# Attention pipeline: two-deep input tile loaded one step ahead, row-max work regrouped over the slots, full step template for the rolled loop, ordering of the normalisation scratch

A Trainium2 kernel in raw Bass, reviewed for correctness before it was run.

## The reference

~~~python
import numpy as np
import jax
import jax.numpy as jnp
def _softmax(x, axis=-1):
    return jax.nn.softmax(x, axis=axis)
def _gelu(x):
    return jax.nn.gelu(x, approximate=True)
def _silu(x):
    return jax.nn.silu(x)
def _sigmoid(x):
    return jax.nn.sigmoid(x)
def _layernorm(x, axis=-1, eps=1e-05):
    m = jnp.mean(x, axis=axis, keepdims=True)
    v = jnp.var(x, axis=axis, keepdims=True)
    return (x - m) / jnp.sqrt(v + eps)
def _scatter_add(tgt, idx, src, axis=0):
    return tgt.at[idx].add(src)
def _segment_sum(src, seg, n):
    return jax.ops.segment_sum(src, seg, n)
kernel_name = 'mk_early_fusion_d1_tok_img4096_r4_e42c46'
def setup_inputs(seed: int=0):
    np.random.seed(seed)
    _w = jnp.asarray
    def _rec_inputs():
        import jax
        import jax.numpy as jnp
        _rk = jax.random.key(seed)
        x = -0.0064186 + 0.999588 * jax.random.normal(jax.random.fold_in(_rk, 1), (32, 128, 64, 2), jnp.float32)
        txt = 0.000163725 + 0.02 * jax.random.normal(jax.random.fold_in(_rk, 2), (32, 77, 1024), jnp.float32)
        return (x, txt)
    x, txt = _rec_inputs()
    def _L0_tok_setup():
        import jax, jax.numpy as jnp
        import numpy as np
        import math
        H, N, C, L_VAL = (128, 64, 1, 1024)
        EPS = 1e-07
        def _reciprocal(x, epsilon):
            xc = jnp.conj(x)
            return xc / (x * xc + epsilon)
        key = jax.random.key(seed)
        k1, k2, k3 = jax.random.split(key, 3)
        log_dt = math.log(0.001) + jax.random.uniform(k1, (H,), dtype=jnp.float32) * (math.log(0.1) - math.log(0.001))
        log_dt = jnp.tile(log_dt[:, None], (1, 2))
        lam_im = jax.random.normal(k2, (N,), dtype=jnp.float32)
        Lambda = jnp.stack([-0.5 * jnp.ones((N,), jnp.float32), lam_im], axis=-1)
        W = jax.random.normal(k3, (C, H, N, 2), dtype=jnp.float32)
        return {'log_dt': log_dt, 'Lambda': Lambda, 'W': W, 'L': L_VAL}
    _L0_tok_all = _L0_tok_setup()
    _L0_tok_in = {k: v for k, v in _L0_tok_all.items() if k in ('log_dt', 'Lambda')}
    del _L0_tok_all
    def _L0_attn_setup():
        import jax, jax.numpy as jnp
        import numpy as np
        B, S, D = (2, 512, 1024)
        NH, NKV = (32, 8)
        HD = D // NH
        NREP = NH // NKV
        SCALE = HD ** (-0.5)
        key = jax.random.key(seed)
        kx, kq, kk, kv, ko = jax.random.split(key, 5)
        s = 0.02
        return {'x': jax.random.normal(kx, (B, S, D), dtype=jnp.float32), 'wq': jax.random.normal(kq, (D, NH * HD), dtype=jnp.float32) * s, 'wk': jax.random.normal(kk, (D, NKV * HD), dtype=jnp.float32) * s, 'wv': jax.random.normal(kv, (D, NKV * HD), dtype=jnp.float32) * s, 'wo': jax.random.normal(ko, (NH * HD, D), dtype=jnp.float32) * s}
    _L0_attn_all = _L0_attn_setup()
    _L0_attn_in = {k: v for k, v in _L0_attn_all.items() if k in ('wq', 'wk', 'wv', 'wo')}
    del _L0_attn_all
    def _L0_ffn_setup():
        import math
        import jax, jax.numpy as jnp
        import numpy as np
        SCALING = 16.0 / 32.0
        def real_fourier_orthogonal_multiply(c):
            n = c.shape[-1]
            sqrt_n = math.sqrt(n)
            pair_scale = math.sqrt(n / 2.0)
            max_f = (n - 1) // 2
            work = c.astype(jnp.float32)
            dc = (work[..., 0] * sqrt_n)[..., None].astype(jnp.complex64)
            cos = work[..., 1:1 + 2 * max_f:2] * pair_scale
            sin = work[..., 2:2 + 2 * max_f:2] * pair_scale
            mid = (cos - 1j * sin).astype(jnp.complex64)
            parts = [dc, mid]
            if n % 2 == 0:
                parts.append((work[..., -1] * sqrt_n)[..., None].astype(jnp.complex64))
            spectrum = jnp.concatenate(parts, axis=-1)
            return jnp.fft.irfft(spectrum, n=n, axis=-1).astype(c.dtype)
        key = jax.random.key(seed)
        ks = jax.random.split(key, 9)
        B, S, D_in, D_out, R0, R1, E = (4, 512, 1024, 1024, 32, 8, 3)
        x = jax.random.normal(ks[0], (B, S, D_in), dtype=jnp.float32)
        W_base = jax.random.normal(ks[1], (D_out, D_in), dtype=jnp.float32) * 0.02
        b_base = jax.random.normal(ks[2], (D_out,), dtype=jnp.float32) * 0.02
        enc0 = jax.random.normal(ks[3], (R0, D_in), dtype=jnp.float32) * 0.02
        enc1 = jax.random.normal(ks[4], (R1, D_in), dtype=jnp.float32) * 0.02
        coefs0 = jax.random.normal(ks[5], (E, D_out, R0), dtype=jnp.float32) * 0.02
        coefs1 = jax.random.normal(ks[6], (E, D_out, R1), dtype=jnp.float32) * 0.02
        mask0 = jax.random.randint(ks[7], (E, D_out, R0), 0, 2).astype(bool)
        mask1 = jax.random.randint(ks[8], (E, D_out, R1), 0, 2).astype(bool)
        return dict(x=x, W_base=W_base, b_base=b_base, enc0=enc0, enc1=enc1, coefs0=coefs0, coefs1=coefs1, mask0=mask0, mask1=mask1)
    _L0_ffn_all = _L0_ffn_setup()
    _L0_ffn_in = {k: v for k, v in _L0_ffn_all.items() if k in ('W_base', 'b_base', 'enc0', 'enc1', 'coefs0', 'coefs1', 'mask0', 'mask1')}
    del _L0_ffn_all
    return {'x': x, 'txt': txt, 'L0_tok_log_dt': _L0_tok_in['log_dt'], 'L0_tok_Lambda': _L0_tok_in['Lambda'], 'L0_attn_wq': _L0_attn_in['wq'], 'L0_attn_wk': _L0_attn_in['wk'], 'L0_attn_wv': _L0_attn_in['wv'], 'L0_attn_wo': _L0_attn_in['wo'], 'L0_ffn_W_base': _L0_ffn_in['W_base'], 'L0_ffn_b_base': _L0_ffn_in['b_base'], 'L0_ffn_enc0': _L0_ffn_in['enc0'], 'L0_ffn_enc1': _L0_ffn_in['enc1'], 'L0_ffn_coefs0': _L0_ffn_in['coefs0'], 'L0_ffn_coefs1': _L0_ffn_in['coefs1'], 'L0_ffn_mask0': _L0_ffn_in['mask0'], 'L0_ffn_mask1': _L0_ffn_in['mask1']}
def reference(x, txt, L0_tok_log_dt, L0_tok_Lambda, L0_attn_wq, L0_attn_wk, L0_attn_wv, L0_attn_wo, L0_ffn_W_base, L0_ffn_b_base, L0_ffn_enc0, L0_ffn_enc1, L0_ffn_coefs0, L0_ffn_coefs1, L0_ffn_mask0, L0_ffn_mask1):
    import jax
    import jax.numpy as jnp
    def _L0_tok_ref(log_dt, Lambda, W, L):
        import jax, jax.numpy as jnp
        import numpy as np
        import math
        H, N, C, L_VAL = (128, 64, 1, 1024)
        EPS = 1e-07
        def _reciprocal(x, epsilon):
            xc = jnp.conj(x)
            return xc / (x * xc + epsilon)
        Lam = Lambda[:, 0] + 1j * Lambda[:, 1]
        Wc = W[..., 0] + 1j * W[..., 1]
        dt = jnp.exp(log_dt)
        dt_Lambda = dt[:, None, 0] * Lambda[None, :, 0] + 1j * (dt[:, None, 1] * Lambda[None, :, 1])
        pos = jnp.arange(L, dtype=jnp.float32)
        gt0 = (Lam.real > 0).astype(dt_Lambda.real.dtype)
        P_max = jax.lax.stop_gradient(dt_Lambda * (gt0 * (L - 1)))
        dt_Lambda_neg = dt_Lambda * (1 - 2 * gt0)
        num = jnp.exp(dt_Lambda_neg) - 1
        den = jnp.exp(dt_Lambda_neg * L) - 1
        Wc = Wc * num * _reciprocal(den * Lam, EPS)
        P = dt_Lambda[..., None] * pos - P_max[..., None]
        K = jnp.einsum('chn,hnl->chl', Wc, jnp.exp(P))
        return K.real.astype(jnp.float32)
    def _L0_attn_ref(x, wq, wk, wv, wo):
        import jax, jax.numpy as jnp
        import numpy as np
        B, S, D = (2, 512, 1024)
        NH, NKV = (32, 8)
        HD = D // NH
        NREP = NH // NKV
        SCALE = HD ** (-0.5)
        b, s, _ = x.shape
        q = (x @ wq).reshape(b, s, NH, HD)
        k = (x @ wk).reshape(b, s, NKV, HD)
        v = (x @ wv).reshape(b, s, NKV, HD)
        k = jnp.repeat(k, NREP, axis=2)
        v = jnp.repeat(v, NREP, axis=2)
        scores = jnp.einsum('bihd,bjhd->bhij', q, k) * SCALE
        causal = jnp.tril(jnp.ones((s, s), dtype=bool))
        scores = jnp.where(causal, scores, jnp.finfo(scores.dtype).min)
        attn = jax.nn.softmax(scores, axis=-1)
        out = jnp.einsum('bhij,bjhd->bihd', attn, v)
        out = out.reshape(b, s, NH * HD)
        return out @ wo
    def _L0_ffn_ref(x, W_base, b_base, enc0, enc1, coefs0, coefs1, mask0, mask1):
        import math
        import jax, jax.numpy as jnp
        import numpy as np
        SCALING = 16.0 / 32.0
        def real_fourier_orthogonal_multiply(c):
            n = c.shape[-1]
            sqrt_n = math.sqrt(n)
            pair_scale = math.sqrt(n / 2.0)
            max_f = (n - 1) // 2
            work = c.astype(jnp.float32)
            dc = (work[..., 0] * sqrt_n)[..., None].astype(jnp.complex64)
            cos = work[..., 1:1 + 2 * max_f:2] * pair_scale
            sin = work[..., 2:2 + 2 * max_f:2] * pair_scale
            mid = (cos - 1j * sin).astype(jnp.complex64)
            parts = [dc, mid]
            if n % 2 == 0:
                parts.append((work[..., -1] * sqrt_n)[..., None].astype(jnp.complex64))
            spectrum = jnp.concatenate(parts, axis=-1)
            return jnp.fft.irfft(spectrum, n=n, axis=-1).astype(c.dtype)
        base = jnp.einsum('bsd,od->bso', x, W_base) + b_base
        e0 = jnp.einsum('bsd,rd->bsr', x, enc0)
        e1 = jnp.einsum('bsd,rd->bsr', x, enc1)
        w0 = coefs0 * mask0.astype(coefs0.dtype)
        w1 = coefs1 * mask1.astype(coefs1.dtype)
        decoded = jnp.einsum('bsr,eor->ebso', e0, w0) + jnp.einsum('bsr,eor->ebso', e1, w1)
        transformed = real_fourier_orthogonal_multiply(decoded)
        update = transformed.sum(axis=0)
        return base + update * SCALING
    h = _L0_tok_ref(L0_tok_log_dt, L0_tok_Lambda, x, 1024)
    h = jnp.concatenate([h, txt], axis=1)
    h = h + _L0_attn_ref(_layernorm(h, axis=-1), L0_attn_wq, L0_attn_wk, L0_attn_wv, L0_attn_wo)
    h = h + _L0_ffn_ref(_layernorm(h, axis=-1), L0_ffn_W_base, L0_ffn_b_base, L0_ffn_enc0, L0_ffn_enc1, L0_ffn_coefs0, L0_ffn_coefs1, L0_ffn_mask0, L0_ffn_mask1)
    return h
_drawn_inputs = setup_inputs
def setup_inputs(seed=0):
    import zlib
    import numpy as np
    out = dict(_drawn_inputs(seed))
    spreads = {}
    factors = {}
    for name, (base, spread) in spreads.items():
        noise = np.random.default_rng([zlib.crc32(name.encode()), seed]).standard_normal(out[name].shape)
        drawn = base * np.exp(spread * noise) if base else spread * noise
        out[name] = jnp.asarray(drawn.astype(out[name].dtype))
    for name, factor in factors.items():
        out[name] = (out[name] * factor).astype(out[name].dtype)
    return out
~~~

## The kernel before

This version deadlocked:

~~~text
DeadlockException: Deadlock detected!
simulate(): machine quiescent with 31 timeline(s) still parked — deadlock:
  core 0 I-15865: parked on DeviceAcquire { device: Engine { engine: DVE, component: WAIT_STAGE }, role: OTHER, parts: DeviceParts { mask: 65535, mode: 0 } }
  core 0 I-1835: parked on SemWait { wait: SyncWait { sync_type: semaphore, id: 139, ant_name: Some("pj_lo"), wait_mode: sem_ge_reg, wait_value: None, wait_reg: Some("SP_tmp_1832") }, receive_overhead_ns: 0 }
  core 0 I-2384: parked on SemWait { wait: SyncWait { sync_type: semaphore, id: 143, ant_name: Some("exp_done"), wait_mode: sem_ge_reg, wait_value: None, wait_reg: Some("Pool_tmp_2381") }, receive_overhead_ns: 8 }
  core 0 I-3412: parked on SemWait { wait: SyncWait { sync_type: semaphore, id: 142, ant_name: Some("st_filled"), wait_mode: sem_ge_reg, wait_value: None, wait_reg: Some("Activation_tmp_3409") }, receive_overhead_ns: 4 }
  core 0 I-5309: parked on SemWait { wait: SyncWait { sync_type: semaphore, id: 147, ant_name: Some("av_done"), wait_mode: sem_ge_reg, wait_value: None, wait_reg: Some("DVE_tmp_5306") }, receive_overhead_ns: 7 }
  core 0 I-5310: parked on DeviceAcquire { device: Engine { engine: DVE, component: WAIT_STAGE }, role: OTHER, parts: DeviceParts { mask: 65535, mode: 0 } }
  core 0 I-9451: parked on DeviceAcquire { device: Engine { engine: PE, component: WAIT_STAGE }, role: OTHER, parts: DeviceParts { mask: 65535, mode: 0 } }
[cut]
~~~

Parts that the change does not touch are left out, as marked.

~~~python
from contextlib import ExitStack
import numpy as np
import concourse.bass as bass
from concourse import mybir
F32 = mybir.dt.float32
F16 = mybir.dt.float16
BF16 = mybir.dt.bfloat16
I32 = mybir.dt.int32
ALU = mybir.AluOpType
ACT = mybir.ActivationFunctionType
AX = mybir.AxisListType
RMAX = bass.bass_isa.ReduceOp.max
P = 128
B = 32
H = 128
N = 64
L = 1024
D = 1024
TXT = 77
S = H + TXT
ROWS = B * S
KC = D // P
NH, NKV, HD = 32, 8, 32
REP = NH // NKV
QW, KW = NH * HD, NKV * HD
R0, R1, E = 32, 8, 3
R = R0 + R1
ROUND = 12582912.0
TWO_PI = 6.283185
LA, LB = 4, L // 4
HC = 8
MROW = 32768.0
STACK = 3 * HD
TOP = {"q": 4.0, "k": 2.0, "o": 8.0, "f": 8.0}
EPS_LN = 1e-5
def wait(eng, sem, value):
    if isinstance(value, int) and value <= 0:
        return
    eng.wait_ge(sem, value)
class Chain:
    def __init__(self, eng, sem):
        self.eng, self.sem, self.base, self.n = eng, sem, 0, 0
    def __call__(self, ins, passed=None):
        ins.then_inc(self.sem, 1)
        self.n += 1
        self.eng.wait_ge(self.sem, self.base + self.n)
        if passed is not None:
            pass_on(self.eng, passed)
def pass_on(eng, passed):
    eng.sem_inc(passed, 1)
def ssm(nc, x, log_dt, lam, hcat):
    NCH = H // HC
    with ExitStack() as ctx:
        sb = lambda n, s, d=F32: ctx.enter_context(nc.sbuf_tensor(n, s, d))
        sem = lambda n: ctx.enter_context(nc.semaphore(n))
# ... lines 56 to 95 left out
        ps = [ctx.enter_context(nc.psum_tensor(f"ps1_{i}", [P, 2, LB], F32)) for i in range(4)]
        pt = [ctx.enter_context(nc.psum_tensor(f"pt1_{i}", [P, 4, P], F32)) for i in range(2)]
# ... lines 98 to 137 left out
        def _(act):
# ... lines 139 to 152 left out
            def results(ch):
                for j in range(HC // 2):
                    n = ch * HC // 2 + j
                    act.wait_ge(mm_done, n + 1)
                    if j == 0 and ch >= 2:
                        act.wait_ge(stored[ch % 2], 16 * LA * (ch // 2))
                    act.copy(ob[:, ch % 2, 2 * j:2 * j + 2, :], ps[n % 4][:]).then_inc(k_read, 1)
            for ch in range(NCH):
                if ch >= 2:
# ... lines 162 to 293 left out
def scale_and_split(nc, ctx, tag, jobs):
    return {k: ctx.enter_context(nc.semaphore(f"{tag}_{k}")) for k in
            ("loaded", "peak", "all_peak", "scale", "hi", "lo", "chain", "made")}
def weight_scales(dve, chain, peak, sc, top):
    chain(dve.tensor_scalar(sc[:, 2:3], peak, 1e-30, None, ALU.max))
    chain(dve.tensor_scalar(sc[:, 3:4].bitcast(I32), sc[:, 2:3].bitcast(I32), 0x7F800000, None, ALU.bitwise_and))
    chain(dve.reciprocal(sc[:, 2:3], sc[:, 3:4]))
    chain(dve.tensor_scalar(sc[:, 0:1], sc[:, 2:3], top, None, ALU.mult))
    chain(dve.tensor_scalar(sc[:, 1:2], sc[:, 3:4], 1.0 / top, None, ALU.mult))
def prep_qkv(nc, wq, wk, wv, qh, ql, kh, kl, qsc, ksc, escale):
    with ExitStack() as ctx:
        sb = lambda n, s, d=F32: ctx.enter_context(nc.sbuf_tensor(n, s, d))
# ... lines 306 to 309 left out
        s_k = ctx.enter_context(nc.semaphore("p2_loaded_k"))
# ... lines 311 to 329 left out
        def _(dve):
            chain = Chain(dve, s["chain"])
            dve.wait_ge(s["loaded"], 16)
            dve.tensor_reduce(peak[:, 0:1], st[0][:].rearrange("p k n -> p (k n)"), AX.X, ALU.max,
                              apply_absolute_value=True).then_inc(s["peak"], 1)
            dve.wait_ge(s_k, 32)
            dve.tensor_reduce(peak[:, 1:2], st[1][:].rearrange("p k n -> p (k n)"), AX.X, ALU.max,
                              apply_absolute_value=True).then_inc(s["peak"], 1)
            for n in range(2):
# ... lines 339 to 343 left out
                for k in range(KC):
                    dve.wait_ge(s["hi"], n * KC + k + 1)
                    dve.scalar_tensor_tensor(lo[n][:, k], st[n][:, k], scs[n][:, 0:1], hi[n][:, k],
                                             ALU.mult, ALU.subtract)
def attention(nc, hcat, acat, qh, ql, kh, kl, escale):
    T = (P, TXT)
    with ExitStack() as ctx:
        sb = lambda n, s, d=F32: ctx.enter_context(nc.sbuf_tensor(n, s, d))
        sem = lambda n: ctx.enter_context(nc.semaphore(n))
        ident = sb("ident3", [P, P])
        ident_bf = sb("ident_bf", [P, P], BF16)
        mask = sb("mask", [P, REP, P], BF16)
        xin = sb("xin", [P, 2, D])
        xth, xtl = sb("xth", [P, 2, KC, S], F16), sb("xtl", [P, 2, KC, S], F16)
        qsh, qsl = sb("qsh", [P, KC, S], F16), sb("qsl", [P, KC, S], F16)
        ksh, ksl = sb("ksh", [P, 2, S], F16), sb("ksl", [P, 2, S], F16)
        vsh, vsl = sb("vsh", [P, 2, NKV, HD + 1], F16), sb("vsl", [P, 2, NKV, HD + 1], F16)
        mh, ml = sb("mh", [NH, S], F16), sb("ml", [NH, S], F16)
        qst = [sb(f"qst{i}", [STACK + 2, NH, S], F16) for i in range(2)]
        kst = [sb(f"kst{i}", [STACK + 2, NKV, S], F16) for i in range(2)]
        vh = [sb(f"vh{i}", [P, 2, NKV, HD + 1], F16) for i in range(2)]
        vl = [sb(f"vl{i}", [P, 2, NKV, HD + 1], F16) for i in range(2)]
        p32 = sb("p32", [P, 2, 3, 2 * S])
        ph = sb("ph", [P, 2, 3, 2 * S], F16)
        pl = sb("pl", [P, 2, 3, 2 * S], F16)
        mx = sb("mx", [P, 2, NH])
        rden = sb("rden", [P, 2, REP])
        ao = sb("ao", [P, 2, 2, D])
        stats = sb("stats", [P, 2, 2, 6])
        mv = sb("mv", [P, 2, 2])
        rs = sb("rs", [P, 4, 2])
        psS = [ctx.enter_context(nc.psum_tensor(f"psS{i}", [P, 512], F32)) for i in range(2)]
        psT = [ctx.enter_context(nc.psum_tensor(f"psT{i}", [P, 512], F32)) for i in range(2)]
        psO = [ctx.enter_context(nc.psum_tensor(f"psO{i}", [P, 2, REP, HD + 1], F32)) for i in range(2)]
        psJ = [ctx.enter_context(nc.psum_tensor(f"psJ{i}", [P, 512], F32)) for i in range(2)]
        passed = sem("passed3")
        pool_c, dve_c, dve_ln, const_ok = sem("pool_c3"), sem("dve_c3"), sem("dve_ln"), sem("const_ok")
        x_in, ln_done = sem("x_in"), sem("ln_done")
        pj_filled, pj_hi, pj_lo = sem("pj_filled"), sem("pj_hi"), sem("pj_lo")
        s_filled, s_read = sem("s_filled"), sem("s_read")
        st_filled, exp_done, masked, hi_done, lo_done = (sem("st_filled"), sem("exp_done"), sem("masked"),
                                                         sem("hi_done"), sem("lo_done"))
        av_done, norm_done, rec_done = sem("av_done"), sem("norm_done"), sem("rec_done")
        q_in = [sem(f"q_in{c}") for c in range(2)]
        k_in = [sem(f"k_in{c}") for c in range(2)]
        m_in, v_in = sem("m_in"), sem("v_in")
        a_out = [sem("a_out0"), sem("a_out1")]
        SLOTS = range(NKV)
        MAXES = [[0], [1], [2], [3], [4, 5], [6], [7], []]
        EXTRA = {0: ("k", 0), 1: ("k", 1), 2: ("v", 0), 3: ("v", 1)}
        def units(has):
            out = []
            for s in SLOTS:
                row = []
                if s == NKV - 1 and has["max"]:
                    row.append(("m", 0))
                if has["qkv"]:
                    row.append(("q", s))
                    if s in EXTRA:
                        row.append(EXTRA[s])
                if s >= 4 and has["ln"]:
                    row.append(("x", s - 4))
                out.append(row)
            return out
        def parts(b):
            return {"att": 0 <= b < B, "last": 0 <= b - 1 < B, "max": 0 <= b + 1 < B, "qkv": 0 <= b + 2 < B, "ln": 0 <= b + 3 < B}
        def count(b):
            return sum(map(len, units(parts(b))))
        FULL = parts(0)
        PER = count(0)
        BEFORE = {b: sum(count(c) for c in range(-3, b)) for b in range(-3, B + 2)}
        def before(b, par):
            return BEFORE[b] if isinstance(b, int) else BEFORE[2] - 2 * PER + b * PER
        def odd(b, par):
            return (BEFORE[b] if isinstance(b, int) else BEFORE[2 + par]) % 2
        def at(rows, kind, n=0):
            return sum(rows, []).index((kind, n))
        def steps(eng, step):
            for b in range(-3, 2):
                step(b, b % 2, parts(b))
            with eng.Fori(1, 14) as i:
                step(i * 2, 0, FULL)
                step(i * 2 + 1, 1, FULL)
            for b in range(28, B + 1):
                step(b, b % 2, parts(b))
        def view(t, slot, k):
            if k < 2:
                return t[:, slot, k, :].rearrange("p (h i) -> p h i", i=S)
            return t[0:TXT, slot, k, 0:REP * TXT].rearrange("p (h i) -> p h i", i=TXT)
        def ps_view(t, k):
            if k < 2:
                return t[:, 0:2 * S].rearrange("p (h i) -> p h i", i=S)
            return t[0:TXT, 0:REP * TXT].rearrange("p (h i) -> p h i", i=TXT)
        def unit_views(kind, n, bank, par):
            ps = psJ[bank]
            if kind == "q":
                return ps[:, 0:S], qsh[:, n, :], qsl[:, n, :]
            if kind == "k":
                return ps[:, 0:S], ksh[:, n, :], ksl[:, n, :]
            if kind == "v":
                r = T[n]
                return (ps[0:r, 0:KW].rearrange("p (g d) -> p g d", d=HD), vsh[0:r, n, :, 0:HD],
                        vsl[0:r, n, :, 0:HD])
            if kind == "m":
                return ps[0:NH, 0:S], mh[:], ml[:]
            t, half = divmod(n, 2)
            cols = slice(t * P, t * P + T[t])
            return (ps[:, 0:4 * T[t]].rearrange("p (c j) -> p c j", j=T[t]),
                    xth[:, 1 - par, 4 * half:4 * half + 4, cols], xtl[:, 1 - par, 4 * half:4 * half + 4, cols])
        def free_place(eng, kind, n, b):
            if kind == "q":
                wait(eng, q_in[n // 4], 16 * 12 * (b + 2))
            if kind == "k":
                wait(eng, k_in[n], 16 * 12 * (b + 2))
            if kind == "v":
                wait(eng, v_in, 32 * (b + 2))
            if kind == "m":
                wait(eng, m_in, 32 * (b + 1))
        block = ctx.enter_context(nc.Block())
        @block.sync
        def _(sp):
# ... lines 465 to 469 left out
            Q_PARTS, K_PARTS = (qsh, qsh, qsl), (ksh, ksl, ksh)
            HALVES = (slice(0, KC // 2), slice(KC // 2, KC))
            def step(b, par, has):
                base = before(b, par)
                rows = units(has)
                early = isinstance(b, int)
                nxt = 1 - par
                if has["max"]:
                    wait(sp, st_filled, 24 * b)
                    pass_on(sp, passed)
                    prev = parts(b - 1) if early else FULL
                    wait(sp, pj_lo, before(b - 1, nxt) + at(units(prev), "q", NKV - 1) + 1)
                    restack(Q_PARTS, qst[nxt], HALVES[1], q_in[1])
                    restack(K_PARTS, kst[nxt], slice(1, 2), k_in[1])
                if has["ln"]:
                    wait(sp, pj_filled, base)
                    pass_on(sp, passed)
                    sp.dma_start(xin[:, 0, :], hcat[bass.ds((b + 3) * S, P), :]).then_inc(x_in, 16)
                    sp.dma_start(xin[0:TXT, 1, :], hcat[bass.ds((b + 3) * S + P, TXT), :]).then_inc(x_in, 16)
                if has["max"]:
                    wait(sp, av_done, 8 * b)
                    pass_on(sp, passed)
                    sp.dma_start(vh[nxt][:], vsh[:]).then_inc(v_in, 16)
                    sp.dma_start(vl[nxt][:], vsl[:]).then_inc(v_in, 16)
                if has["last"]:
                    store(b - 1, nxt)
                if has["qkv"]:
                    wait(sp, pj_lo, base + at(rows, "q", 3) + 1)
                    pass_on(sp, passed)
                    wait(sp, st_filled, 24 * b + 12)
                    restack(Q_PARTS, qst[par], HALVES[0], q_in[0])
                    wait(sp, pj_lo, base + at(rows, "k", 0) + 1)
                    restack(K_PARTS, kst[par], slice(0, 1), k_in[0])
                if has["max"]:
                    wait(sp, pj_lo, base + at(rows, "m") + 1)
                    sp.dma_start(qst[nxt][STACK:STACK + 1, :, :], mh[:]).then_inc(m_in, 16)
                    sp.dma_start(qst[nxt][STACK + 1:STACK + 2, :, :], ml[:]).then_inc(m_in, 16)
            def store(b, par):
                sp.wait_ge(norm_done, 8 * b + 8)
                pass_on(sp, passed)
                sp.dma_start(acat[bass.ds(b * S, P), :], ao[:, par, 0, :]).then_inc(a_out[par], 16)
                sp.dma_start(acat[bass.ds(b * S + P, TXT), :], ao[0:TXT, par, 1, :]).then_inc(a_out[par], 16)
            sp.wait_ge(const_ok, 1)
            steps(sp, step)
            for q in a_out:
                sp.wait_ge(q, 32 * B // 2)
        @block.gpsimd
        def _(pool):
            chain = Chain(pool, pool_c)
            chain(pool.memset(ident[:], 0.0))
            chain(pool.affine_select(out=ident[:], in_=ident[:], compare_op=ALU.not_equal, fill=1.0, base=0,
                                     pattern=[[-1, P]], channel_multiplier=1))
            chain(pool.tensor_copy(ident_bf[:], ident[:]))
            chain(pool.memset(mask[:], 0.0))
            chain(pool.affine_select(out=mask[:], in_=mask[:], compare_op=ALU.is_ge, fill=-1e38, base=0,
                                     pattern=[[0, REP], [-1, P]], channel_multiplier=1))
            for i in range(2):
                chain(pool.memset(kst[i][STACK:STACK + 2], MROW))
            chain(pool.memset(vsh[:], 0.0))
            chain(pool.memset(vsl[:], 0.0))
            chain(pool.memset(vsh[:, :, :, HD:HD + 1], 1.0))
            chain(pool.memset(mv[:], 1.0))
            chain(pool.memset(p32[:, :, 2, :], 0.0))
            pool.memset(xin[:, 1, :], 0.0).then_inc(const_ok, 1)
            def step(b, par, has):
                if not has["att"]:
                    return
                for g in SLOTS:
                    for k in range(3):
                        pool.wait_ge(exp_done, 24 * b + 3 * g + k + 1)
                        pass_on(pool, passed)
                        v = view(p32, g % 2, k)
                        v = v[:, :, 0:P] if k < 2 else v
                        w = v.shape[2]
                        pool.affine_select(out=v, in_=v, compare_op=ALU.is_ge, fill=0.0, base=0,
                                           pattern=[[0, v.shape[1]], [1, w]],
# ... lines 546 to 548 left out
        def _(act):
            act.wait_ge(const_ok, 1)
            def step(b, par, has):
                base, k0 = before(b, par), odd(b, par)
                rows = units(has)
                n = 0
                for g in SLOTS:
                    if has["att"]:
                        for k in range(3):
                            act.wait_ge(st_filled, 24 * b + 3 * g + k + 1)
                            wait(act, lo_done, 24 * b + 3 * (g - 2) + k + 1)
                            act.activation(view(p32, g % 2, k), ps_view(psT[(g + k) % 2], k), ACT.Exp,
                                           scale=(escale[:, 0:1] if k < 2 else escale[0:TXT, 0:1])
                                           ).then_inc(exp_done, 1)
                        wait(act, av_done, 8 * b + g - 1)
                        for k in range(3):
                            act.wait_ge(masked, 24 * b + 3 * g + k + 1)
# ... lines 566 to 572 left out
                        else:
                            act.copy(hi, src).then_inc(pj_hi, 1)
                        n += 1
            steps(act, step)
        @block.vector
        def _(dve):
            dve.wait_ge(const_ok, 1)
            def norm(b, par, g):
                n = 8 * b + g
                if g == 0:
                    wait(dve, a_out[par], 16 * (b - par))
                dve.wait_ge(av_done, n + 1)
                o = psO[g % 2]
                dve.reciprocal(rden[:, 0, :], o[:, 0, :, HD]).then_inc(rec_done, 1)
                dve.reciprocal(rden[0:TXT, 1, :], o[0:TXT, 1, :, HD]).then_inc(rec_done, 1)
                dve.wait_ge(rec_done, 2 * n + 2)
                for t in range(2):
                    r = T[t]
                    dst = ao[0:r, par, t, g * P:(g + 1) * P].rearrange("p (h d) -> p h d", d=HD)
                    ins = dve.tensor_tensor(dst, o[0:r, t, :, 0:HD],
                                            rden[0:r, t, :].unsqueeze(2).broadcast_to([r, REP, HD]), ALU.mult)
                ins.then_inc(norm_done, 1)
            LINKS = 20
            def layer_norm(b, g):
                chain = Chain(dve, dve_ln)
                chain.base = LINKS * (b + 3)
                if g < 2:
                    if g == 0:
                        dve.wait_ge(x_in, 32 * (b + 4))
                    chain.n = 3 * g
                    for h in range(2):
                        chain(dve.bn_stats(stats[0:T[g], g, h, :], xin[0:T[g], g, 512 * h:512 * h + 512]), passed)
                    chain(dve.bn_aggr(mv[0:T[g], g, :], stats[0:T[g], g]))
                elif g == 2:
                    chain.n = 6
                    rsqrt(dve, chain, rs, mv[:, :, 1])
                else:
                    chain.n = 18
                    for t in range(2):
                        r = T[t]
                        dve.tensor_scalar(xin[0:r, t, :], xin[0:r, t, :], mv[0:r, t, 0:1],
                                          rs[0:r, 3, t:t + 1], ALU.subtract, ALU.mult).then_inc(ln_done, 1)
                    dve.sem_inc(dve_ln, 2)
            def take_maxes(b, j, base):
                for k in range(3):
                    dve.wait_ge(s_filled, 24 * (b + 1) + 3 * j + k + 1)
                    if j == 0 and k == 0:
                        wait(dve, pj_filled, base)
                    src = psS[(j + k) % 2]
                    if k == 0:
                        v, dst = src[:].rearrange("p (h i) -> p h i", i=P), mx[:, 0, 4 * j:4 * j + 4]
                    else:
                        v = src[0:TXT, 0:2 * S].rearrange("p (h i) -> p h i", i=S)
                        dst = mx[0:TXT, 1, 4 * j + 2 * k - 2:4 * j + 2 * k]
                    dve.tensor_reduce(dst, v, AX.X, ALU.max).then_inc(s_read, 1)
            def split_unit(b, par, bank, kind, m, count_):
                src, hi, lo = unit_views(kind, m, bank, par)
# ... lines 630 to 634 left out
            def step(b, par, has):
# ... lines 636 to 638 left out
                for g in SLOTS:
                    groups = MAXES[g] if has["max"] else []
                    for j in groups[:1]:
                        take_maxes(b, j, base)
                    if has["att"]:
                        for k in range(3):
                            dve.wait_ge(hi_done, 24 * b + 3 * g + k + 1)
                            dve.tensor_tensor(view(pl, g % 2, k), view(p32, g % 2, k), view(ph, g % 2, k),
                                              ALU.subtract).then_inc(lo_done, 1)
                    if has["att"] and g:
                        norm(b, par, g - 1)
                    if has["last"] and not g:
                        norm(b - 1, 1 - par, NKV - 1)
                    for kind, m in rows[g][:1]:
                        split_unit(b, par, (k0 + n) % 2, kind, m, base + n + 1)
                        n += 1
                    for j in groups[1:]:
                        take_maxes(b, j, base)
                    for kind, m in rows[g][1:]:
                        split_unit(b, par, (k0 + n) % 2, kind, m, base + n + 1)
                        n += 1
                    if has["ln"] and g < 4:
                        layer_norm(b, g)
            steps(dve, step)
        @block.tensor
        def _(pe):
            pe.wait_ge(const_ok, 1)
            def scores(b, par, g, k):
                if g == 0 and k == 0:
                    pe.wait_ge(m_in, 32 * (b + 1))
                K, Q = kst[par], qst[par]
                wait(pe, exp_done, 24 * b + 3 * g + k - 1)
                ps = psT[(g + k) % 2]
                if k < 2:
                    m = pe.matmul(ps[:, 0:2 * S], K[:, g, 0:P], Q[:, 4 * g + 2 * k:4 * g + 2 * k + 2, :],
                                  start=True, stop=True)
                else:
                    m = pe.matmul(ps[0:TXT, 0:REP * TXT], K[:, g, P:S], Q[:, 4 * g:4 * g + 4, P:S],
                                  start=True, stop=True)
                m.then_inc(st_filled, 1)
            def weigh(b, par, g):
                if g == 0:
                    pe.wait_ge(v_in, 32 * (b + 1))
                pe.wait_ge(lo_done, 24 * b + 3 * g + 3)
                wait(pe, norm_done, 8 * b + g - 1)
                o = psO[g % 2]
                VH, VL = vh[par], vl[par]
                for r in range(REP):
                    def blocks(t):
                        v = view(t, g % 2, r // 2)[:, r % 2, :]
                        return v[:, 0:P], v[:, P:S], view(t, g % 2, 2)[:, r, :]
                    (h00, h01, h11), (l00, l01, l11) = blocks(ph), blocks(pl)
                    first = [(h00, VH, 0), (h00, VL, 0), (l00, VH, 0)]
# ... lines 692 to 697 left out
            def score_rows(b, par, j, k):
                pe.wait_ge(q_in[j // 4], 16 * 12 * (b + 1))
                pe.wait_ge(k_in[j // 4], 16 * 12 * (b + 1))
                K, Q = kst[par], qst[par]
                wait(pe, s_read, 24 * b + 3 * j + k - 1)
                ps = psS[(j + k) % 2]
                if k == 0:
                    pe.matmul(ps[:], ident_bf[:], mask[:], start=True, stop=False, skip_group_check=True)
                    for r in range(REP):
                        m = pe.matmul(ps[:, r * P:(r + 1) * P], Q[0:STACK, 4 * j + r, 0:P], K[0:STACK, j, 0:P],
                                      start=False, stop=r == REP - 1, skip_group_check=True)
                else:
                    v = ps[0:TXT, 0:2 * S].rearrange("p (h i) -> p h i", i=S)
                    pe.matmul(v[:, :, P:S], ident_bf[0:TXT, 0:TXT], mask[0:TXT, 0:2, 0:TXT],
                              start=True, stop=False, skip_group_check=True)
                    for r in range(2):
# ... lines 714 to 716 left out
            def unit(kind, n, bank, b, par, ks):
                ps, first, last = psJ[bank], ks[0] == 0, ks[-1] == KC - 1
                if kind in "qk":
                    wh, wl = (qh, ql) if kind == "q" else (kh, kl)
                    c = slice(n * P, (n + 1) * P)
                    for k in ks:
                        pe.matmul(ps[:, 0:S], wh[:, k, c], xth[:, par, k, :], start=k == 0, stop=False)
                        pe.matmul(ps[:, 0:S], wh[:, k, c], xtl[:, par, k, :], start=False, stop=False)
                        m = pe.matmul(ps[:, 0:S], wl[:, k, c], xth[:, par, k, :], start=False, stop=k == KC - 1)
                elif kind == "v":
                    r, c = T[n], slice(n * P, n * P + T[n])
                    for k in ks:
                        pe.matmul(ps[0:r, 0:KW], xth[:, par, k, c], kh[:, k, KW:], start=k == 0, stop=False)
                        pe.matmul(ps[0:r, 0:KW], xth[:, par, k, c], kl[:, k, KW:], start=False, stop=False)
                        m = pe.matmul(ps[0:r, 0:KW], xtl[:, par, k, c], kh[:, k, KW:], start=False,
                                      stop=k == KC - 1)
                elif not last:
                    return
                elif kind == "m":
                    pe.wait_ge(s_read, 24 * (b + 2))
                    pe.transpose(ps[0:NH, 0:P], mx[:, 0, :], ident[:])
                    m = pe.transpose(ps[0:NH, P:S], mx[0:TXT, 1, :], ident[0:TXT, 0:TXT])
                else:
                    t, half = divmod(n, 2)
                    pe.wait_ge(ln_done, 2 * (b + 4))
                    r = T[t]
                    for k in range(4):
                        c = 4 * half + k
                        m = pe.transpose(ps[:, k * r:(k + 1) * r], xin[0:r, t, c * P:(c + 1) * P], ident[0:r, 0:r])
                if last:
                    m.then_inc(pj_filled, 1)
            FRONT, BACK = range(KC // 2), range(KC // 2, KC)
            def step(b, par, has):
                base, k0 = before(b, par), odd(b, par)
                rows = units(has)
                n = 0
                for g in SLOTS:
                    groups = MAXES[g] if has["max"] else []
                    def maxes(which, ks):
                        for j in which:
                            for k in ks:
                                score_rows(b + 1, 1 - par, j, k)
                    def project(which, ks):
                        if which < len(rows[g]):
                            kind, m = rows[g][which]
                            if ks is FRONT:
                                wait(pe, pj_lo, base + max(n + which - 1, 0))
                            unit(kind, m, (k0 + n + which) % 2, b, par, ks)
                    if has["att"]:
                        scores(b, par, g, 0)
                        scores(b, par, g, 1)
                    maxes(groups[:1], (0, 1))
                    project(0, FRONT)
                    if has["att"]:
                        scores(b, par, g, 2)
                    maxes(groups[:1], (2,))
                    project(0, BACK)
                    if has["att"] and g:
                        weigh(b, par, g - 1)
                    if has["last"] and not g:
                        weigh(b - 1, 1 - par, NKV - 1)
                    maxes(groups[1:], (0, 1))
                    project(1, FRONT)
# ... lines 780 to 795 left out
def prep_out(nc, wo, w_base, enc0, enc1, coefs, masks, fourier, woh, wol, wfh, wfl, osc, fsc, ksc):
    HALF = 512
    with ExitStack() as ctx:
        sb = lambda n, s, d=F32: ctx.enter_context(nc.sbuf_tensor(n, s, d))
        sem = lambda n: ctx.enter_context(nc.semaphore(n))
        st = [sb("st_o", [P, KC, D]), sb("st_f", [P, KC, D])]
        wb = sb("wb", [P, KC, D])
        fm = sb("fm", [P, 2, D])
        ident = sb("ident4", [P, P])
        enc = sb("enc", [R, D])
        cf = [sb("cf0", [P, KC, E, R0]), sb("cf1", [P, KC, E, R1])]
# ... lines 807 to 811 left out
        psG = [ctx.enter_context(nc.psum_tensor(f"psG{i}", [P, HALF], F32)) for i in range(2)]
        psW = [ctx.enter_context(nc.psum_tensor(f"psW{i}", [P, HALF], F32)) for i in range(4)]
# ... lines 814 to 909 left out
def output(nc, hcat, acat, bias, out, woh, wol, wfh, wfl, osc, fsc):
    HALF = 512
    NT = -(-ROWS // P)
    LAST = ROWS - P
    NEW = ROWS - (NT - 1) * P
    with ExitStack() as ctx:
        sb = lambda n, s, d=F32: ctx.enter_context(nc.sbuf_tensor(n, s, d))
        sem = lambda n: ctx.enter_context(nc.semaphore(n))
# ... lines 918 to 928 left out
        psT = [ctx.enter_context(nc.psum_tensor(f"ps5T{i}", [P, HALF], F32)) for i in range(4)]
        psO = [ctx.enter_context(nc.psum_tensor(f"ps5O{i}", [P, HALF], F32)) for i in range(2)]
        psF = [ctx.enter_context(nc.psum_tensor(f"ps5F{i}", [P, HALF], F32)) for i in range(2)]
# ... lines 932 to 939 left out
        ln_c, ln_done, hb_done = sem("ln_c"), sem("ln_done5"), sem("hb_done")
        def parts(t):
            return {"o": 0 <= t < NT, "a": 0 <= t + 1 < NT, "f": 0 <= t - 1 < NT}
        def steps(eng, step):
# ... lines 944 to 954 left out
        def _(sp):
            sp.dma_start(bias_sb[:], bias.rearrange("(o d) -> o d", o=1).broadcast_to([P, D])).then_inc(bias_in, 16)
            def load_a(t, par):
                wait(sp, a_filled, 2 * (t - 1))
                pass_on(sp, passed)
                sp.dma_start(a_in[:, par, :], acat[bass.ds(row(t), P), :]).then_inc(a_arr[par], 16)
            def load_h(t, par):
                wait(sp, o_read, 2 * (t - 1))
                pass_on(sp, passed)
                sp.dma_start(h_in[:, par, :], hcat[bass.ds(row(t), P), :]).then_inc(h_arr[par], 16)
            def store(t, par):
                sp.wait_ge(f_read, 2 * t + 2)
# ... lines 967 to 969 left out
                else:
                    sp.dma_start(out[bass.ds(t * P, P), :], y[:, par, :]).then_inc(out_ok[par], 16)
            load_a(0, 0)
            def step(t, par, has):
# ... lines 974 to 984 left out
        def _(pool):
            chain = Chain(pool, pool_c)
            chain(pool.memset(ident[:], 0.0))
            pool.affine_select(out=ident[:], in_=ident[:], compare_op=ALU.not_equal, fill=1.0, base=0,
                               pattern=[[-1, P]], channel_multiplier=1).then_inc(const_ok, 1)
            pool.wait_ge(bias_in, 16)
            def step(t, par, has):
                if has["o"]:
                    pool.wait_ge(o_read, 2 * t + 2)
                    wait(pool, f_read, 2 * (t - 1))
                    pool.tensor_tensor(hb[:, par, :], h2[:], bias_sb[:], ALU.add).then_inc(hb_done, 1)
            steps(pool, step)
# ... lines 997 to 1010 left out
        def _(dve):
# ... lines 1012 to 1017 left out
            LINKS = 15
            def step(t, par, has):
                if has["f"]:
                    split(2 * (t - 1), x_hi, x_lo, xth, xtl, 0)
                if has["o"]:
                    dve.wait_ge(h_arr[par], 8 * (t - par) + 16)
                    wait(dve, hb_done, t)
                    for h in range(2):
                        c = slice(h * HALF, (h + 1) * HALF)
# ... lines 1027 to 1036 left out
                    assert chain.n == LINKS, chain.n
                    wait(dve, x_filled, 2 * t)
                    dve.tensor_scalar(xh[:], h2[:], mv[:, 0:1], rs[:, 3, :], ALU.subtract, ALU.mult).then_inc(ln_done, 1)
                if has["a"]:
                    split(2 * (t + 1), a_hi, a_lo, ath, atl, 2)
# ... lines 1042 to 1052 left out
        def _(pe):
            pe.wait_ge(const_ok, 1)
            def turn(src, first, filled, lo_sem, n):
                for h in range(2):
                    wait(pe, lo_sem, n - 1 + h)
                    for k in range(4):
                        c = (4 * h + k) * P
                        m = pe.transpose(psT[first + h][:, k * P:(k + 1) * P], src[:, c:c + P], ident[:])
                    m.then_inc(filled, 1)
            def project(ps, th, tl, wh, wl, filled):
                for h in range(2):
                    c = slice(h * HALF, (h + 1) * HALF)
# ... lines 1065 to 1069 left out
            def step(t, par, has):
                if has["f"]:
                    pe.wait_ge(ln_done, t)
                    turn(xh, 0, x_filled, x_lo, 2 * (t - 1))
                if has["o"]:
                    pe.wait_ge(a_lo, 2 * t + 2)
                    wait(pe, o_read, 2 * t)
                    project(psO, ath, atl, woh, wol, o_filled)
                if has["a"]:
                    pe.wait_ge(a_arr[1 - par], 8 * (t + 1 - (1 - par)) + 16)
                    turn(a_in[:, 1 - par, :], 2, a_filled, a_lo, 2 * (t + 1))
                if has["f"]:
                    pe.wait_ge(x_lo, 2 * t)
                    wait(pe, f_read, 2 * (t - 1))
                    project(psF, xth, xtl, wfh, wfl, f_filled)
            steps(pe, step)
def build(nc, x, txt, log_dt, lam, wq, wk, wv, wo, w_base, b_base, enc0, enc1, coefs0, coefs1, mask0, mask1,
          fourier, out, hcat, acat):
    with nc.semaphore("txt_in") as txt_in, nc.Block() as block:
        @block.scalar
        def _(act):
            act.dma_start(hcat.rearrange("(c s) d -> c s d", s=S)[:, H:S, :], txt).then_inc(txt_in, 16)
            act.wait_ge(txt_in, 16)
    ssm(nc, x, log_dt, lam, hcat)
    with ExitStack() as ctx:
        sb = lambda n, s, d=F16: ctx.enter_context(nc.sbuf_tensor(n, s, d))
        ksc = sb("ksc", [P, 4], F32)
        with ExitStack() as inner:
            sb3 = lambda n, s, d=F16: inner.enter_context(nc.sbuf_tensor(n, s, d))
# ... lines 1099 to 1117 left out
_INS = ["x", "txt", "L0_tok_log_dt", "L0_tok_Lambda", "L0_attn_wq", "L0_attn_wk", "L0_attn_wv", "L0_attn_wo",
        "L0_ffn_W_base", "L0_ffn_b_base", "L0_ffn_enc0", "L0_ffn_enc1", "L0_ffn_coefs0", "L0_ffn_coefs1",
        "L0_ffn_mask0", "L0_ffn_mask1"]
def kernel(**inputs):
# ... lines 1122 to 1125 left out
    for name in _INS:
# ... lines 1127 to 1130 left out
        args.append(nc.dram_tensor(f"in_{name}", a.shape, mybir.dt.from_np(a.dtype), kind="ExternalInput").ap())
    arrays["in_fourier"] = fourier_matrix(D)
    args.append(nc.dram_tensor("in_fourier", (D, D), F32, kind="ExternalInput").ap())
    args.append(nc.dram_tensor("out_0", (ROWS, D), F32, kind="ExternalOutput").ap())
    args.append(nc.dram_tensor("hcat", (ROWS, D), F32, kind="Internal").ap())
    args.append(nc.dram_tensor("acat", (ROWS, D), F32, kind="Internal").ap())
# ... lines 1137 to 1140 left out
~~~

## The change

The attention phase is a software pipeline over 32 batches in which each step attends batch b, takes row maxima for b+1, projects b+2, normalises b+3 and now prefetches b+4. `xin` gets two parity slots with one semaphore each, so that layer norm does not wait for a load issued in its own step. The last row-max group and the `m` unit move one slot earlier, which gives the max rows time to arrive before the next step's scores. The rolled loop takes its template from `parts(2)`, which has every stage active, and `norm` waits for its predecessor before it refills `rden`.

~~~diff
--- before.py
+++ after.py
@@ -352,9 +352,9 @@
         sem = lambda n: ctx.enter_context(nc.semaphore(n))
         ident = sb("ident3", [P, P])
         ident_bf = sb("ident_bf", [P, P], BF16)
         mask = sb("mask", [P, REP, P], BF16)
-        xin = sb("xin", [P, 2, D])
+        xin = sb("xin", [P, 2, 2, D])
         xth, xtl = sb("xth", [P, 2, KC, S], F16), sb("xtl", [P, 2, KC, S], F16)
         qsh, qsl = sb("qsh", [P, KC, S], F16), sb("qsl", [P, KC, S], F16)
         ksh, ksl = sb("ksh", [P, 2, S], F16), sb("ksl", [P, 2, S], F16)
         vsh, vsl = sb("vsh", [P, 2, NKV, HD + 1], F16), sb("vsl", [P, 2, NKV, HD + 1], F16)
@@ -377,9 +377,9 @@
         psO = [ctx.enter_context(nc.psum_tensor(f"psO{i}", [P, 2, REP, HD + 1], F32)) for i in range(2)]
         psJ = [ctx.enter_context(nc.psum_tensor(f"psJ{i}", [P, 512], F32)) for i in range(2)]
         passed = sem("passed3")
         pool_c, dve_c, dve_ln, const_ok = sem("pool_c3"), sem("dve_c3"), sem("dve_ln"), sem("const_ok")
-        x_in, ln_done = sem("x_in"), sem("ln_done")
+        x_in, ln_done = [sem("x_in0"), sem("x_in1")], sem("ln_done")
         pj_filled, pj_hi, pj_lo = sem("pj_filled"), sem("pj_hi"), sem("pj_lo")
         s_filled, s_read = sem("s_filled"), sem("s_read")
         st_filled, exp_done, masked, hi_done, lo_done = (sem("st_filled"), sem("exp_done"), sem("masked"),
                                                          sem("hi_done"), sem("lo_done"))
@@ -388,15 +388,15 @@
         k_in = [sem(f"k_in{c}") for c in range(2)]
         m_in, v_in = sem("m_in"), sem("v_in")
         a_out = [sem("a_out0"), sem("a_out1")]
         SLOTS = range(NKV)
-        MAXES = [[0], [1], [2], [3], [4, 5], [6], [7], []]
+        MAXES = [[0], [1], [2], [3], [4, 5], [6, 7], [], []]
         EXTRA = {0: ("k", 0), 1: ("k", 1), 2: ("v", 0), 3: ("v", 1)}
         def units(has):
             out = []
             for s in SLOTS:
                 row = []
-                if s == NKV - 1 and has["max"]:
+                if s == NKV - 2 and has["max"]:
                     row.append(("m", 0))
                 if has["qkv"]:
                     row.append(("q", s))
                     if s in EXTRA:
@@ -405,12 +405,12 @@
                     row.append(("x", s - 4))
                 out.append(row)
             return out
         def parts(b):
-            return {"att": 0 <= b < B, "last": 0 <= b - 1 < B, "max": 0 <= b + 1 < B, "qkv": 0 <= b + 2 < B, "ln": 0 <= b + 3 < B}
+            return {"att": 0 <= b < B, "last": 0 <= b - 1 < B, "max": 0 <= b + 1 < B, "qkv": 0 <= b + 2 < B, "ln": 0 <= b + 3 < B, "load": 0 <= b + 4 < B}
         def count(b):
             return sum(map(len, units(parts(b))))
-        FULL = parts(0)
+        FULL = parts(2)
         PER = count(0)
         BEFORE = {b: sum(count(c) for c in range(-3, b)) for b in range(-3, B + 2)}
         def before(b, par):
             return BEFORE[b] if isinstance(b, int) else BEFORE[2] - 2 * PER + b * PER
@@ -480,13 +480,12 @@
                     prev = parts(b - 1) if early else FULL
                     wait(sp, pj_lo, before(b - 1, nxt) + at(units(prev), "q", NKV - 1) + 1)
                     restack(Q_PARTS, qst[nxt], HALVES[1], q_in[1])
                     restack(K_PARTS, kst[nxt], slice(1, 2), k_in[1])
-                if has["ln"]:
+                if has["load"]:
                     wait(sp, pj_filled, base)
                     pass_on(sp, passed)
-                    sp.dma_start(xin[:, 0, :], hcat[bass.ds((b + 3) * S, P), :]).then_inc(x_in, 16)
-                    sp.dma_start(xin[0:TXT, 1, :], hcat[bass.ds((b + 3) * S + P, TXT), :]).then_inc(x_in, 16)
+                    load(b + 4, par)
                 if has["max"]:
                     wait(sp, av_done, 8 * b)
                     pass_on(sp, passed)
                     sp.dma_start(vh[nxt][:], vsh[:]).then_inc(v_in, 16)
@@ -503,14 +502,18 @@
                 if has["max"]:
                     wait(sp, pj_lo, base + at(rows, "m") + 1)
                     sp.dma_start(qst[nxt][STACK:STACK + 1, :, :], mh[:]).then_inc(m_in, 16)
                     sp.dma_start(qst[nxt][STACK + 1:STACK + 2, :, :], ml[:]).then_inc(m_in, 16)
+            def load(b, par):
+                sp.dma_start(xin[:, par, 0, :], hcat[bass.ds(b * S, P), :]).then_inc(x_in[par], 16)
+                sp.dma_start(xin[0:TXT, par, 1, :], hcat[bass.ds(b * S + P, TXT), :]).then_inc(x_in[par], 16)
             def store(b, par):
                 sp.wait_ge(norm_done, 8 * b + 8)
                 pass_on(sp, passed)
                 sp.dma_start(acat[bass.ds(b * S, P), :], ao[:, par, 0, :]).then_inc(a_out[par], 16)
                 sp.dma_start(acat[bass.ds(b * S + P, TXT), :], ao[0:TXT, par, 1, :]).then_inc(a_out[par], 16)
             sp.wait_ge(const_ok, 1)
+            load(0, 0)
             steps(sp, step)
             for q in a_out:
                 sp.wait_ge(q, 32 * B // 2)
         @block.gpsimd
@@ -529,9 +532,9 @@
             chain(pool.memset(vsl[:], 0.0))
             chain(pool.memset(vsh[:, :, :, HD:HD + 1], 1.0))
             chain(pool.memset(mv[:], 1.0))
             chain(pool.memset(p32[:, :, 2, :], 0.0))
-            pool.memset(xin[:, 1, :], 0.0).then_inc(const_ok, 1)
+            pool.memset(xin[:, :, 1, :], 0.0).then_inc(const_ok, 1)
             def step(b, par, has):
                 if not has["att"]:
                     return
                 for g in SLOTS:
@@ -581,8 +584,9 @@
                 n = 8 * b + g
                 if g == 0:
                     wait(dve, a_out[par], 16 * (b - par))
                 dve.wait_ge(av_done, n + 1)
+                wait(dve, norm_done, n)
                 o = psO[g % 2]
                 dve.reciprocal(rden[:, 0, :], o[:, 0, :, HD]).then_inc(rec_done, 1)
                 dve.reciprocal(rden[0:TXT, 1, :], o[0:TXT, 1, :, HD]).then_inc(rec_done, 1)
                 dve.wait_ge(rec_done, 2 * n + 2)
@@ -592,26 +596,27 @@
                     ins = dve.tensor_tensor(dst, o[0:r, t, :, 0:HD],
                                             rden[0:r, t, :].unsqueeze(2).broadcast_to([r, REP, HD]), ALU.mult)
                 ins.then_inc(norm_done, 1)
             LINKS = 20
-            def layer_norm(b, g):
+            def layer_norm(b, par, g):
                 chain = Chain(dve, dve_ln)
                 chain.base = LINKS * (b + 3)
+                x = xin[:, 1 - par]
                 if g < 2:
                     if g == 0:
-                        dve.wait_ge(x_in, 32 * (b + 4))
+                        dve.wait_ge(x_in[1 - par], 16 * (b + 4 + par))
                     chain.n = 3 * g
                     for h in range(2):
-                        chain(dve.bn_stats(stats[0:T[g], g, h, :], xin[0:T[g], g, 512 * h:512 * h + 512]), passed)
+                        chain(dve.bn_stats(stats[0:T[g], g, h, :], x[0:T[g], g, 512 * h:512 * h + 512]), passed)
                     chain(dve.bn_aggr(mv[0:T[g], g, :], stats[0:T[g], g]))
                 elif g == 2:
                     chain.n = 6
                     rsqrt(dve, chain, rs, mv[:, :, 1])
                 else:
                     chain.n = 18
                     for t in range(2):
                         r = T[t]
-                        dve.tensor_scalar(xin[0:r, t, :], xin[0:r, t, :], mv[0:r, t, 0:1],
+                        dve.tensor_scalar(x[0:r, t, :], x[0:r, t, :], mv[0:r, t, 0:1],
                                           rs[0:r, 3, t:t + 1], ALU.subtract, ALU.mult).then_inc(ln_done, 1)
                     dve.sem_inc(dve_ln, 2)
             def take_maxes(b, j, base):
                 for k in range(3):
@@ -657,9 +662,9 @@
                     for kind, m in rows[g][1:]:
                         split_unit(b, par, (k0 + n) % 2, kind, m, base + n + 1)
                         n += 1
                     if has["ln"] and g < 4:
-                        layer_norm(b, g)
+                        layer_norm(b, par, g)
             steps(dve, step)
         @block.tensor
         def _(pe):
             pe.wait_ge(const_ok, 1)
@@ -741,9 +746,9 @@
                     pe.wait_ge(ln_done, 2 * (b + 4))
                     r = T[t]
                     for k in range(4):
                         c = 4 * half + k
-                        m = pe.transpose(ps[:, k * r:(k + 1) * r], xin[0:r, t, c * P:(c + 1) * P], ident[0:r, 0:r])
+                        m = pe.transpose(ps[:, k * r:(k + 1) * r], xin[0:r, 1 - par, t, c * P:(c + 1) * P], ident[0:r, 0:r])
                 if last:
                     m.then_inc(pj_filled, 1)
             FRONT, BACK = range(KC // 2), range(KC // 2, KC)
             def step(b, par, has):
~~~

## The check

The check is the build for the chip, then a run in the instruction-level simulator with its race detector on. The run must end, and the outputs must be finite and agree with the reference within bounds. The ways it can end:

A. it passes
B. a data race: two accesses to the same memory (SBUF, PSUM or DRAM) that nothing orders, a PSUM bank conflict among them
C. a semaphore race: a wait that different increments can meet, or an increment or clear that is not ordered with a wait and can change what the wait sees
D. deadlock or hang: instructions wait on each other for ever, whether the build finds the cycle, the simulator stops, or the run times out
E. NaN or inf turns up in an output or on the way
F. wrong values: finite, but they differ from the reference by more than the check allows
G. a read of memory that was never written or still holds another tile's data, or an access out of bounds
H. the build refuses the kernel: no space, an operand or instruction that the hardware rules do not allow, or a check of the builder such as low-precision accumulation
I. the chip stops the program with an error

## The review, before the run

**Loop template.** The old `FULL = parts(0)` has `last` False, because b-1 = -1. Inside `Fori`, nobody then ran `weigh(b-1, .., 7)`, `norm(b-1, .., 7)` or `store(b-1)`. At b=2, `norm(2, 0, 0)` waits for `av_done` 17 while PE has produced only 15, which matches the DVE wait in the dump. `parts(2)` has all six flags set. The unit list ignores `last` and `load`, so `PER = count(0)` is still 17 (8 q, 2 k, 2 v, 4 x, 1 m). It is odd, which agrees with `odd()` using `BEFORE[2 + par]`.

**`xin` slots.**
- Batch n lives in slot n%2. `load(b + 4, par)` writes slot par; layer norm and the transposes of batch b+3 use `1 - par`.
- The slot's old tenant is batch b+2, transposed in step b-1. SP waits `pj_filled >= base`, which covers every unit of step b-1. PE had waited `ln_done`, so DVE's in-place write is ordered as well.
- Loads are `load(0, 0)` plus steps -3..27, giving batches 0..31 once each. The last row touched is 31*205+205 = 6560 = ROWS.

**`x_in` counts.** Batch n needs 32*(n//2+1). For b=-3 (par 1) the wait is 16*2 = 32. For b=-2 it is 32 on the other semaphore, and for b=-1 it is 64. No later load on that semaphore can be issued before the wait has passed, so other increments cannot satisfy it.

**`mv`, `rs`, `stats` reuse.** The `x_in` wait no longer orders the previous step's `tensor_scalar` reads. DVE's split of x3 in step b-1 still does: it follows ACT, `pj_filled`, and PE's `ln_done` wait. This assumes the unshown body of `split_unit` waits on `pj_hi`.

**`norm`.** n runs 0, 1, 2, … without gaps, including slot 7 in the next step. `wait(dve, norm_done, n)` therefore asks only for the preceding norm and closes the write-after-read on `rden`. That wait is needed: as the Trainium skill's VectorE page says, program order on that engine is not a data fence.

**MAXES and `m`.**
- Slot 5 now holds groups 6 and 7, in the same shape as slot 4 with 4 and 5. Scores (7,0) wait for (6,1) to be read, which DVE does at the head of slot 5. (7,2) waits for (7,0), which comes after `norm(4)` and the q5 split, both already fed by PE.
- `m` in slot 6 waits `s_read` 24*(b+2), complete when DVE ends slot 5.
- Row 6 is m, q6, x2 at unit indices 12..14. x2 needs `pj_lo` base+13, meaning `m` is split. DVE does that after `norm(5)`, and PE issues `weigh(5)` before x2. There is no cycle.
- psS parity `(j+k)%2` equals 3j+k mod 2, so the order stays 0..7.
- SP looks up `at(rows, "m")` and `at(.., "q", 7)` by name, so they follow the new order.

**Tail.** Step 28 normalises batch 31 with no load; SP's `pj_lo` q7 wait still protects `vsh`. In step 30 `m` is the only unit and index 0 works. Step 32 has only `last`, so the final stores happen and each `a_out` reaches 512.

**Space.** `xin` grows from 8 to 16 KiB per partition. The attention tensors come to about 113 KiB, plus an estimated 48 KiB of qkv weights. That is below the roughly 208 KiB usable in the Trainium skill's SBUF page. PSUM stays at eight banks.

**Initialisation.** The pool memset covers both slots, and SP waits `const_ok` before `load(0, 0)`.

**Least trust.** The unshown end of PE's step must run a third unit and advance `n` in any slot; the old slot 7 already needed that. Later loop trips, `prep_out` and `output` lie after the old stopping point, so this run says nothing about them. The visible counts in `output` (`a_arr`, `h_arr`, `hb_done`) agree.

Chances: A 63%, B 10%, C 4%, D 9%, E 1%, F 8%, G 2%, H 2%, I 1%.

Forecast: A

## The result

The version passed the check.

## Why

**The loop template decides first.** In the old code `FULL = parts(0)` makes `"last": 0 <= b - 1 < B` false, so no trip of the rolled loop served slot 7 of the previous batch.

Take the first loop step, b = 2, in code order. PE's slot 0 skips `weigh(b - 1, 1 - par, NKV - 1)`. In slot 1 PE issues `weigh(2, 0, 0)`, and after that weigh `av_done` has had 7 + 8 + 1 = 16 increments. DVE's `norm(2, 0, 0)`, also in slot 1, waits for 17.

DVE stops there, before it splits slot 1's first unit. PE, in slot 2, reaches `wait(pe, pj_lo, base + max(n + which - 1, 0))` with n = 4. It needs base + 3 and has base + 2. DVE lacks a weigh that PE never issues, and PE later waits for DVE.

The dump fits: it lists `av_done` among the waits under a `DVE_tmp` register and `pj_lo` among those under an `SP_tmp` register.

`FULL = parts(2)` sets all six flags, and they hold for b = 2 to 27. `load` is the tightest: b = 27 loads batch 31. A loop running one batch further would have read `hcat` past row 6560.

**Two `xin` slots.** `load(b + 4, par)` fills slot par while layer norm and the transposes of batch b+3 use `1 - par`. The old tenant, batch b+2, was transposed in step b-1, and `wait(sp, pj_filled, base)` covers all units of that step. Indexing the transpose with `par` would have read the tile being loaded.

**One semaphore per slot.** Batch n needs 32·(n//2 + 1), and `16 * (b + 4 + par)` gives that for both parities. The next load on the same semaphore comes only after the earlier batch's transposes, which follow its layer norm. With a single `x_in`, the prefetch could add to the count while batch b+3 is still waited for. The Trainium skill's page on DMA bandwidth and descriptors describes that shared-count hazard. Not run.

**Regrouped maxima.** Slot 5 now takes groups 6 and 7. PE's (7,2) needs (7,0) read. DVE reads it after `norm` of slot 4 and the split of q5, both of which PE feeds earlier in slot 5, so this wait closes no cycle. `m` in slot 6 waits `s_read` 24·(b + 2), which DVE completes in slot 5. Leaving `s == NKV - 1` in `units` would, as the code reads, have delayed `m` by one slot. Moving `m` to slot 5 instead would have closed a cycle: as first unit of its row, PE would wait there for reads of maxima it issues later. Not run.

**`rden`.** `wait(dve, norm_done, n)` makes the reciprocals of norm n follow norm n-1's multiply. PE's own `norm_done` wait before that `weigh` asks for n - 1, one short of norm n-1's increment. In full steps PE's `pj_lo` and `s_read` waits reach past norm n-1 as well, but step 31 has no units and no maxima and so has neither. The index n runs without gaps, so the wait is always met.

**What stays open.** The earlier run stopped in a deadlock, so it does not settle whether the old code had races. No run with only the template changed is shown. It is therefore not settled whether the second `xin` slot, the regrouping or the `norm_done` wait was needed for the pass.

## On a chip

The pass shows ordering and values in the simulator, not accuracy or speed on silicon. The Trainium skill's page on ScalarE's activation LUTs gives `exp` measured errors of up to 165 ULP for inputs in [1, 2), and the softmax runs through `ACT.Exp`; whether the simulator models that error is not shown. No chip run is shown.

## The review in hindsight

The forecast was right. The deciding step was to evaluate `parts(0)` and `parts(2)` flag by flag, to see that the old loop dropped slot 7 of each previous batch, and to match that with the parked DVE wait. Checking that `PER` stays 17, because the units ignore `last` and `load`, closed the most likely side effect. The `xin` counts were worked out for both parities.

Two steps are weaker than they read. "while PE has produced only 15" omits `weigh(2, 0, 0)`, which PE issues in slot 1 without needing the blocked norm. By the code the count at the stop is 16, still one short of 17, so the conclusion stands.

"That wait is needed" rests on the VectorE page, whose measured cases are reads after writes. The hazard on `rden` is a write after a read, and the one run shown without the wait ended in the deadlock. The code supports a smaller claim: the `av_done` wait does not order those two accesses in every step (step 31 is one where it does not), and the new wait does.

## What to carry to other kernels

When a rolled loop takes its stage flags from one representative step, evaluate every flag at that step and at the first and last real trip; one false flag can remove a producer whose count a later wait still expects. When a load becomes a prefetch, give each in-flight slot its own semaphore, as the Trainium skill's DMA page advises. Then recompute the wait value for each parity. When work moves between slots, walk every engine involved in code order and check that no wait's supplier sits behind a wait that in turn needs the waiter.
